# A change to a kernel

A Trainium2 kernel in raw Bass. Each change is traced through the code before it is run; then its result is given, and at the end why.

## The inputs

The reference program's inputs, by name, type and shape:

~~~text
dense_ctx: float32 [1024, 16]
ids: int32 [1024, 39]
tbl_0: float32 [1250, 16]
tbl_1: float32 [12500, 16]
tbl_2: float32 [125000, 16]
tbl_3: float32 [1000, 16]
tbl_4: float32 [125000, 16]
tbl_5: float32 [1250, 16]
tbl_6: float32 [125000, 16]
tbl_7: float32 [1250, 16]
tbl_8: float32 [125000, 16]
tbl_9: float32 [1000, 16]
tbl_10: float32 [125000, 16]
tbl_11: float32 [1250, 16]
tbl_12: float32 [125000, 16]
tbl_13: float32 [125000, 16]
tbl_14: float32 [1250, 16]
tbl_15: float32 [1250, 16]
tbl_16: float32 [125000, 16]
tbl_17: float32 [1000, 16]
tbl_18: float32 [125000, 16]
tbl_19: float32 [1000, 16]
tbl_20: float32 [12500, 16]
tbl_21: float32 [1000, 16]
tbl_22: float32 [1000, 16]
tbl_23: float32 [125000, 16]
tbl_24: float32 [1250, 16]
tbl_25: float32 [125000, 16]
tbl_26: float32 [125000, 16]
tbl_27: float32 [12500, 16]
tbl_28: float32 [1250, 16]
tbl_29: float32 [1000, 16]
tbl_30: float32 [1250, 16]
tbl_31: float32 [125000, 16]
tbl_32: float32 [125000, 16]
tbl_33: float32 [1250, 16]
tbl_34: float32 [1250, 16]
tbl_35: float32 [1000, 16]
tbl_36: float32 [12500, 16]
tbl_37: float32 [12500, 16]
tbl_38: float32 [1250, 16]
W_top1: float32 [208, 512]
b_top1: float32 [512]
W_top2: float32 [512, 256]
b_top2: float32 [256]
W_top3: float32 [256, 1]
L0_rec_W0: float32 [1521, 128]
L0_rec_W1: float32 [2496, 128]
~~~

## The kernel

This version passes the check below. Parts that the changes do not touch are left out, as marked.

~~~python
from contextlib import ExitStack
import numpy as np
import concourse.bass as bass
from concourse import mybir
ALU = mybir.AluOpType
ACT = mybir.ActivationFunctionType
AX = mybir.AxisListType
F32 = mybir.dt.float32
F32R = mybir.dt.float32r
BF16 = mybir.dt.bfloat16
I32 = mybir.dt.int32
P = 128
BATCH, FIELDS, DIM, MAPS = 1024, 39, 16, 128
NEXT = MAPS // 2
DENSE, TOP1, TOP2 = 16, 512, 256
BLOCKS = BATCH // P
QUARTERS = 4
TILES = BLOCKS * QUARTERS
DT = DIM // QUARTERS
BANK = 512
COLS = DT * P
PAIR = 2
WIDE = PAIR * COLS
SHIFTS = FIELDS // 2 + 1
# ... lines 25 to 65 stand in the diff
        if kind in TOWER and at < 0:
            kind = "-"
        layer = layer_of(kind)
        n = done.get((layer, at), 0)
        done[layer, at] = n + 1
        events.append((kind, at, PAIR * n))
# ... lines 72 to 88 stand in the diff
    for s in range(SHIFTS):
        for f in range(FIELDS):
            g = (f + s) % FIELDS
            a[s % REP * FIELDS + f, s // REP] = f * FIELDS + g
            if s:
# ... lines 94 to 107 stand in the diff
        for f in range(FIELDS):
            for g in {f, (f + s) % FIELDS}:
                fold[s % REP * FIELDS + f, s // REP, g] = -1 if s else 2
    return fold
def build(nc, ids, tables, sel_in, fold_in, w0a_in, w0b_in, w1_in, dense_in, top1_in, b1_in, top2_in, b2_in,
          top3_in, eye_in, out):
# ... lines 114 to 128 stand in the diff
        for kind, _, _ in events:
# ... lines 130 to 136 stand in the diff
    for e, (kind, tile, c) in enumerate(events):
# ... lines 138 to 151 stand in the diff
        n = upto[name][e] - back
        return None if n < 1 else upto[name].index(n)
    with ExitStack() as ctx:
        def sb(name, shape, dt=F32):
            return ctx.enter_context(nc.sbuf_tensor(name, shape, dt))
        def sem(name):
# ... lines 158 to 177 stand in the diff
        warm = sb("warm", [P, 1])
        feat_c = sb("feat_c", [P, P])
        feat_d = sb("feat_d", [P, P])
        act1 = sb("act1", [P, TOP1 // P, P])
        act2 = sb("act2", [P, TOP2 // P, P])
        top1 = sb("top1", [P, 2, TOP1])
        top2 = sb("top2", [P, TOP1 // P, TOP2])
        top3 = sb("top3", [P, TOP2 // P])
# ... lines 186 to 209 stand in the diff
        w_ready = sem("w_ready")
        sel_ready = sem("sel_ready")
        filled = sem("filled")
        copied = sem("copied")
        squared = sem("squared")
        multiplied = sem("multiplied")
# ... lines 216 to 222 stand in the diff
        direct_feats = sem("direct_feats")
        cur_feats = sem("cur_feats")
        top1_act = sem("top1_act")
        top2_act = sem("top2_act")
        y_ready = sem("y_ready")
        stored = sem("stored")
# ... lines 229 to 235 stand in the diff
                    slots_of(e, i)
# ... lines 237 to 250 stand in the diff
            return (e - head) // per_block, (e - head) % per_block
        @block.sync
# ... lines 253 to 275 stand in the diff
            def load_dense(b, i):
                src = dense_in[b] if isinstance(i, int) else dense_in[bass.ds(b + i, 1)].rearrange("a d n -> (a d) n")
# ... lines 278 to 300 stand in the diff
            sp.dma_start(b1[:], b1_in).then_inc(top_loaded, 16)
# ... lines 302 to 309 stand in the diff
            sp.dma_start(out, y_row[:, P:]).then_inc(stored, 16)
# ... lines 311 to 410 stand in the diff
                    dve.wait_ge(filled, through("fills", first["M", b - 1], i))
                dve.tensor_reduce(feat[lo:P, :], maps[lo:P, which].rearrange("p q (d b) -> p b (q d)", d=DT),
# ... lines 413 to 424 stand in the diff
                    if last["0", QUARTERS * c + QUARTERS - 1] + SUM_LAG == e:
                        sum_dims(0, feat_d, NEXT, c, i, direct_ready, direct_feats)
# ... lines 427 to 438 stand in the diff
            dve.wait_ge(sel_loaded, 32)
            dve.tensor_copy(sel[:].rearrange("p s m -> p (s m)"), stage_sel)
            dve.tensor_copy(eye[:], eye_f[:]).then_inc(sel_ready, 1)
# ... lines 442 to 488 stand in the diff
            def copy_y(e, b, i):
                at = (b + 1) * P + i * P
                to = y_row[:, at:at + P] if isinstance(i, int) else y_row[:, bass.ds(at, P)]
                act.copy(to, slot_of(e)[0:1, 1, 0:P]).then_inc(y_ready, 1)
            def tower(e, i):
                kind, b, _ = events[e]
                act.wait_ge(filled, through("fills", e, i))
                if kind == "M":
                    for m in range(TOP1 // P):
                        ins = act.activation(act1[:, m, :], slot_of(e)[:, 0, m * P:(m + 1) * P], ACT.Relu,
                                             bias=b1[:, m:m + 1])
                    ins.then_inc(top1_act, 1)
                    copy_y(e, b - 1, i)
                if kind == "N":
                    for m in range(TOP2 // P):
                        ins = act.activation(act2[:, m, :], slot_of(e)[:, 0, m * P:(m + 1) * P], ACT.Relu,
                                             bias=b2[:, m:m + 1])
                    ins.then_inc(top2_act, 1)
# ... lines 507 to 524 stand in the diff
            act.wait_ge(w_ready, 1)
            act.wait_ge(top_loaded, 5 * 16)
            timeline(act, slots_of)
        @block.tensor
        def _(pe):
            def third_layer(e, b, i):
                pe.wait_ge(top2_act, b + 2 + i)
                for q in range(TOP2 // P):
                    ins = pe.matmul(slot_of(e)[0:1, 1, 0:P], top3[:, q:q + 1], act2[:, q, :],
                                    start=(q == 0), stop=(q == TOP2 // P - 1))
                return ins
            def fill(e, i):
                kind, tile, c = events[e]
                was = user_before(e, "slots", SLOTS)
                if was is not None:
                    of, b = events[was][:2]
                    if of == "T":
# ... lines 542 to 555 stand in the diff
                    return
                if kind == "M":
                    third_layer(e, tile - 1, i)
                    pe.wait_ge(dense_loaded, 16 * (tile + 1) + i * 16)
                    pe.wait_ge(direct_feats, tile + 1 + i)
                    pe.wait_ge(cur_feats, tile + 1 + i)
                    for m in range(TOP1 // P):
                        for q, f in enumerate((feat_c, feat_d)):
                            ins = pe.matmul(to[:, 0, m * P:(m + 1) * P], top1[:, q, m * P:(m + 1) * P], f[:],
                                            start=(q == 0), stop=(q == 1))
                    ins.then_inc(filled, 1)
                    return
                if kind == "N":
                    pe.wait_ge(top1_act, tile + 1 + i)
                    for m in range(TOP2 // P):
                        for q in range(TOP1 // P):
                            ins = pe.matmul(to[:, 0, m * P:(m + 1) * P], top2[:, q, m * P:(m + 1) * P], act1[:, q, :],
                                            start=(q == 0), stop=(q == TOP1 // P - 1))
                    ins.then_inc(filled, 1)
                    return
                if kind == "T":
                    pe.wait_ge(split, 4 * (tile // QUARTERS) + 4 + i * 4)
                    flat = to[0:KR, 0, :].bitcast(BF16)
                    for d in range(DT):
# ... lines 580 to 636 stand in the diff
def kernel(**inputs):
    import concourse.bacc as bacc
    from concourse.bass_utils import run_bass_kernel_spmd
    nc = bacc.Bacc("TRN2", target_bir_lowering=False, num_devices=1)
    arrays = {}
    def given(name, a):
        a = np.ascontiguousarray(a)
        arrays[name] = a
        return nc.dram_tensor(name, a.shape, mybir.dt.from_np(a.dtype), kind="ExternalInput").ap()
    def rows_of(w, index):
        w = np.concatenate([w, np.zeros((1, w.shape[1]), w.dtype)])
        return w[index].reshape(index.shape[0], -1)
# ... lines 649 to 655 stand in the diff
    top1[:, 0] = t1[NEXT:NEXT + MAPS]
    top1[NEXT:, 1] = t1[0:NEXT]
    top1[0:DENSE, 1] = t1[NEXT + MAPS:]
# ... lines 659 to 665 stand in the diff
        given("w1_dram", rows_of(w1, w1_at)),
        given("dense_dram", np.asarray(inputs["dense_ctx"]).reshape(BLOCKS, P, DENSE).transpose(0, 2, 1)),
        given("top1_dram", top1),
        given("b1_dram", np.asarray(inputs["b_top1"]).reshape(-1, P).T),
        given("top2_dram", np.asarray(inputs["W_top2"]).reshape(-1, P, TOP2).transpose(1, 0, 2)),
        given("b2_dram", np.asarray(inputs["b_top2"]).reshape(-1, P).T),
        given("top3_dram", np.asarray(inputs["W_top3"]).reshape(-1, P).T),
        given("eye_dram", np.eye(P, dtype=np.float32)),
        nc.dram_tensor("y_dram", (1, BATCH), F32, kind="ExternalOutput").ap(),
# ... lines 675 to 677 left out
    return r.results[0]["y_dram"].reshape(BATCH, 1)
~~~

## The check

Each version is built for the chip and then run in the instruction-level simulator with its race detector on. The run must end, and the outputs must be finite and agree with the reference within bounds. A version can fail by a data race, a semaphore race, a deadlock, NaN or inf, wrong values, a read of memory that it has not written, or a refusal by the build. The simulator fills memory that was never written with NaN and refuses most reads of bytes that still belong to an earlier tile. The race detector takes semaphore waits and drains, with what follows from them, as order. Queue order serves between TensorE's matmuls and transposes, except in the row-tile case below; on another engine it does not order a compute instruction's write after an earlier compute instruction's read, whatever the distance. It also counts as data races, when nothing orders them, two engines on one PSUM bank and 32-partition quadrant, reads included; two matmuls from different row tiles of one tiling mode into one bank and quadrant; and two Pool instructions in which different Q7 cores both read or both write the same 16 partitions, the cores being counted from each operand's start partition. A wait on an engine's compute instruction covers its earlier compute instructions. Most reads of SBUF or PSUM bytes last written under another tensor's name are refused, padding included.

## Change 1, to the kernel above

~~~diff
--- before.py
+++ after.py
@@ -25,41 +25,47 @@
 REP = 3
 ROWS0 = REP * FIELDS
 CH0 = -(-SHIFTS // REP)
+PARTS = 3
+KR = PARTS * FIELDS
 CH1 = -(-FIELDS // 2)
-PARTS = 3
-SELS = CH0 + CH1
-STEPS0 = -(-CH0 // PAIR)
-BLOCK_EVENTS = ("1D01T0110110D11", "1D01101M011T0D11", "1DN0110110110D1T", "1D0110110110D1T")
-FIRST_EVENTS = ("1D1011010101D1T", "PDM0110101110D1T")
-LAST_EVENTS = ("1D0P1011011T0D1", "1D01101M1011T0D1", "1D01N1011011T0D1", "1101101101DT0D1",
-               "1D0P10110110TD1", "1D01101M10110TD1", "1D01NP01P01PT0D1", "1D0P10PP01PT0D1")
-AHEAD = {"1": 0, "P": 0, "D": 0, "0": 2, "Z": 2, "T": 3}
-LAYER0, LAYER1, TOWER = "0Z", "1PD", "MNY"
+FPAD = 2 * CH1
+TILE_EVENTS = "FF0F0F0F0FTFFFF"
+FIRST_EVENTS = "FFZFZFZFZFTFFFF"
+TOWER_AT = {1: (12, "M"), 2: (7, "N")}
+AHEAD = {"F": 0, "S": 0, "V": 0, "0": 1, "Z": 1, "T": 2}
+LAYER0, LAYER1, SPLITS, TOWER = "0Z", "FSV", "0ZSV", "MNY"
+HEAD_EVENTS = [("T", 0), ("T", 1)] + [("Z", 0)] * 4
+TAIL_EVENTS = [("-", None)] * 6 + [(k, BLOCKS - 1) for k in TOWER]
 RING = 4
-LOOK = 3
-PE_LOW_LAG = 1
-HEAD_EVENTS = [("T", 0), ("T", 1)] + [("Z", 0)] * STEPS0 + [("Z", 1)] * STEPS0 + [("T", 2)]
-TAIL_EVENTS = [("-", None)] * 6 + [(k, BLOCKS - 1) for k in TOWER]
-SLOTS = 3
-NBUF = 7
+XRING = 2
+SLOTS = 2
+NSPLIT = 4
 NSQ = 4
-NKEPT = 4
-STORE_LAG = 2
-LEAD = 5
+NPROD = 8
+FILL_LEAD = 3
+MULT_LEAD = 3
+ACT_LEAD = 2
+LOW_LEAD = 1
 LOW_LAG = 1
-RELU_LAG = 3
-HEAD_RELU_LAG = 1
+SPREAD_LEAD = 9
+STORE_LAG = 0
+RELU_LAG = 2
 SUM_LAG = RELU_LAG + 2
-GATHER_FIRST = 21
-FIRST_TABLES = 28
-GATHER_REST = 15
-SPLIT_AT = 18
-MOST = 36
+SPLIT_AT = 28
+GATHER_AT = 33
 def layer_of(kind):
     return "1" if kind in LAYER1 else "0" if kind in LAYER0 else kind
+def block_events():
+    tiles = []
+    for q in range(QUARTERS):
+        kinds = list(TILE_EVENTS)
+        if q in TOWER_AT:
+            at, kind = TOWER_AT[q]
+            kinds.insert(at, kind)
+        tiles.append("".join(kinds))
+    return tiles
 def plan():
     events, done = [], {}
-    tiles = FIRST_EVENTS + BLOCK_EVENTS[len(FIRST_EVENTS):] + BLOCK_EVENTS * (BLOCKS - 3) + LAST_EVENTS
     def add(kind, at):
         if kind in AHEAD and at >= TILES:
             return
@@ -72,17 +78,15 @@
     for kind, tile in HEAD_EVENTS:
         add(kind, tile)
     for t in range(TILES):
-        for kind in tiles[t]:
-            add(kind, t // QUARTERS - 1 if kind in TOWER else t + AHEAD[kind])
+        kinds = FIRST_EVENTS if t == 0 else block_events()[t % QUARTERS]
+        for kind in kinds:
+            if kind == "M" and t // QUARTERS > 0:
+                add("M", t // QUARTERS - 1)
+            else:
+                add(kind, t // QUARTERS - 1 if kind in TOWER else t + AHEAD[kind])
     for kind, b in TAIL_EVENTS:
         add(kind, b)
     return events
-def spread_steps():
-    found = set()
-    for kinds in FIRST_EVENTS + BLOCK_EVENTS + LAST_EVENTS:
-        steps = [k for k in kinds if k in LAYER1]
-        found |= {n for n, k in enumerate(steps) if k == "D"}
-    return sorted(found)
 def pairs():
     a = -np.ones((ROWS0, CH0), np.int64)
     b = -np.ones((ROWS0, CH0), np.int64)
@@ -94,14 +98,12 @@
                 b[s % REP * FIELDS + f, s // REP] = g * FIELDS + f
     return a, b
 def selections():
-    sel = np.zeros((PARTS, FIELDS, SELS, P), np.float32)
+    sel = np.zeros((PARTS, FIELDS, CH0, ROWS0), np.float32)
     for s in range(SHIFTS):
         for f in range(FIELDS):
             for g in (f, (f + s) % FIELDS):
                 sel[:, g, s // REP, s % REP * FIELDS + f] = 1
-    for f in range(FIELDS):
-        sel[:, f, CH0 + f // 2, f % 2 * NEXT:f % 2 * NEXT + NEXT] = 1
-    return sel.reshape(PARTS * FIELDS, SELS, P)
+    return sel.reshape(KR, CH0, ROWS0)
 def own_squares():
     fold = np.zeros((ROWS0, CH0, FIELDS), np.float32)
     for s in range(SHIFTS):
@@ -114,15 +116,11 @@
     events = plan()
     n_ev = len(events)
     head = len(HEAD_EVENTS)
-    per_block = sum(map(len, BLOCK_EVENTS))
+    per_block = sum(map(len, block_events()))
     block_at = [head + per_block * b for b in range(BLOCKS)]
-    KR = PARTS * FIELDS
-    SPREAD = spread_steps()
-    FIELDS_STEP = 2 * PAIR
-    NF = FIELDS_STEP * len(SPREAD)
-    assert all(step * FIELDS_STEP >= MOST or (step + 1) * FIELDS_STEP <= MOST for step in SPREAD)
-    counted = {"fills": "T1P" + LAYER0 + TOWER, "slots": "T1P" + LAYER0 + TOWER, "steps": LAYER0 + LAYER1,
-               "copies": "T", "steps0": LAYER0, "steps1": LAYER1, "kept": "PD", "low_v": "1Z", "low_p": "0PD"}
+    split_chunks = [c for c in range(0, CH1, PAIR) if any(k in "SV" and at == c for k, _, at in events)]
+    counted = {"fills": "T" + LAYER0 + TOWER, "slots": "T" + LAYER0 + TOWER, "copies": "T", "steps0": LAYER0,
+               "splits": SPLITS, "steps1": LAYER1, "native": "F", "rounds": "SV", "low_v": "ZV", "low_p": "0S"}
     upto = {}
     for name, kinds in counted.items():
         n, upto[name] = 0, []
@@ -130,7 +128,8 @@
             n += kind in kinds
             upto[name].append(n)
     a_block = {name: to[block_at[2]] - to[block_at[1]] for name, to in upto.items()}
-    assert not (a_block["slots"] % SLOTS or a_block["steps"] % NBUF or a_block["steps0"] % NSQ or a_block["kept"] % NKEPT)
+    assert not (a_block["slots"] % SLOTS or a_block["splits"] % NSPLIT or a_block["steps0"] % NSQ
+                or a_block["steps1"] % NPROD)
     def through(name, e, i):
         return upto[name][e] + i * a_block[name]
     first, last = {}, {}
@@ -138,14 +137,16 @@
         layer = layer_of(kind)
         first.setdefault((layer, tile), e)
         last[layer, tile] = e
-    first_spread = min(e for e, event in enumerate(events) if event[0] == "D")
-    last_spread = {tile: e for e, (kind, tile, _) in enumerate(events) if kind == "D"}
-    def buf(e):
-        return (upto["steps"][e] - 1) % NBUF
+    def opens(e):
+        return first[layer_of(events[e][0]), events[e][1]] == e
+    def closes(e):
+        return last[layer_of(events[e][0]), events[e][1]] == e
+    def prod(e):
+        return (upto["steps1"][e] - 1) % NPROD
+    def half(e):
+        return (upto["splits"][e] - 1) % NSPLIT
     def sq(e):
         return (upto["steps0"][e] - 1) % NSQ
-    def kept(e):
-        return (upto["kept"][e] - 1) % NKEPT
     def slot_of(e):
         return slot[(upto["slots"][e] - 1) % SLOTS]
     def user_before(e, name, back):
@@ -158,20 +159,22 @@
             return ctx.enter_context(nc.semaphore(name))
         ids_now = sb("ids_now", [P, FIELDS], I32)
         rows = sb("rows", [P, FIELDS * DIM])
-        rows_kept = sb("rows_kept", [P, DIM, NF])
-        xrows = sb("xrows", [NF, RING, COLS])
+        rows_kept = sb("rows_kept", [P, DIM, FPAD])
+        xrows = sb("xrows", [FPAD, XRING, COLS])
         rest = sb("rest", [P, DIM, FIELDS])
         parts = sb("parts", [P, DIM, PARTS, FIELDS], BF16)
         xparts = sb("xparts", [KR, RING, COLS], BF16)
-        hid = sb("hid", [P, RING, COLS])
         maps = sb("maps", [P, 2, QUARTERS, COLS])
         squares = sb("squares", [P, NSQ, WIDE])
-        products = sb("products", [P, NKEPT, WIDE])
-        zh = sb("zh", [P, NBUF, WIDE], F32R)
-        zl = sb("zl", [P, NBUF, WIDE], F32R)
-        wh = sb("wh", [P, SELS, MAPS], F32R)
-        wl = sb("wl", [P, SELS, MAPS], F32R)
-        sel = sb("sel", [KR, SELS, P], BF16)
+        products = sb("products", [P, NPROD, WIDE])
+        zh = sb("zh", [P, NSPLIT, WIDE], F32R)
+        zl = sb("zl", [P, NSPLIT, WIDE], F32R)
+        w0h = sb("w0h", [ROWS0, CH0, MAPS], F32R)
+        w0l = sb("w0l", [ROWS0, CH0, MAPS], F32R)
+        w1 = sb("w1", [P, CH1, MAPS])
+        w1h = sb("w1h", [P, CH1, MAPS], F32R)
+        w1l = sb("w1l", [P, CH1, MAPS], F32R)
+        sel = sb("sel", [KR, CH0, ROWS0], BF16)
         fold = sb("fold", [ROWS0, CH0, FIELDS])
         eye = sb("eye", [P, P], BF16)
         eye_f = sb("eye_f", [P, P])
@@ -186,24 +189,23 @@
         b1 = sb("b1", [P, TOP1 // P])
         b2 = sb("b2", [P, TOP2 // P])
         y_row = sb("y_row", [1, P + BATCH])
-        x_dram = nc.dram_tensor("x_dram", (RING, 2, NF // 2, COLS), F32, kind="Internal").ap()
-        stage_sel = maps[:].rearrange("p a q c -> p (a q c)")[0:KR, 0:SELS * P]
-        stage_w1 = squares[:].rearrange("p a c -> p (a c)")[:, 0:CH1 * MAPS]
-        stage_w0a = squares[:].rearrange("p a c -> p (a c)")[0:ROWS0, CH1 * MAPS:SELS * MAPS]
+        x_dram = nc.dram_tensor("x_dram", (RING, 2, CH1, COLS), F32, kind="Internal").ap()
+        stage_sel = maps[:].rearrange("p a q c -> p (a q c)")[0:KR, 0:CH0 * ROWS0]
+        stage_w0a = squares[:].rearrange("p a c -> p (a c)")[0:ROWS0, 0:CH0 * MAPS]
         stage_w0b = products[:, 0, 0:CH0 * MAPS][0:ROWS0]
         psum = ctx.enter_context(nc.psum_tensor("psum", [P, 8, BANK], F32))
         slot = [psum[:, PAIR * s:PAIR * s + PAIR, :] for s in range(SLOTS)]
-        acc = [psum[:, SLOTS * PAIR + s, :] for s in range(2)]
+        acc = [psum[:, 4 + s, :] for s in range(2)]
+        hid = psum[:, 6:8, :]
         ids_loaded = sem("ids_loaded")
-        w_loaded = sem("w_loaded")
+        w0_loaded = sem("w0_loaded")
+        w1_loaded = sem("w1_loaded")
         sel_loaded = sem("sel_loaded")
         top_loaded = sem("top_loaded")
-        gathered_most = sem("gathered_most")
         gathered = sem("gathered")
-        split_most = sem("split_most")
         split = sem("split")
         setup_v = sem("setup_v")
-        spread = [sem(f"spread{n}") for n in range(NKEPT)]
+        spread = [sem(f"spread{n}") for n in range(NPROD)]
         x_stored = [sem(f"x_stored{n}") for n in range(RING)]
         dense_loaded = sem("dense_loaded")
         folded = sem("folded")
@@ -216,7 +218,8 @@
         rounded = sem("rounded")
         low_v = sem("low_v")
         low_p = sem("low_p")
-        summed = sem("summed")
+        split_done = sem("split_done")
+        native_done = sem("native_done")
         hid_ready = sem("hid_ready")
         direct_ready = sem("direct_ready")
         cur_ready = sem("cur_ready")
@@ -229,7 +232,7 @@
         block = ctx.enter_context(nc.Block())
         loop_from, loop_to = 1, BLOCKS - 2
         def timeline(engine, slots_of):
-            for e in range(-max(LOOK, LEAD), block_at[loop_from]):
+            for e in range(-max(FILL_LEAD, SPREAD_LEAD), block_at[loop_from]):
                 slots_of(e, 0)
             with engine.Fori(0, loop_to - loop_from) as i:
                 for e in range(block_at[loop_from], block_at[loop_from + 1]):
@@ -237,14 +240,15 @@
             for e in range(block_at[loop_to], n_ev + SUM_LAG):
                 slots_of(e, 0)
         def wait_low(engine, e, i):
-            if events[e][0] in "1Z":
+            if events[e][0] in "ZV":
                 engine.wait_ge(low_v, through("low_v", e, i))
             else:
                 engine.wait_ge(low_p, through("low_p", e, i))
-        def spreads(e):
-            return sum(events[x][0] == "D" and kept(x) == kept(e) for x in range(e + 1))
-        def rows_in(b):
-            return 16 * (FIELDS * (b + 1) - MOST)
+        def wait_read(engine, e, i):
+            if events[e][0] == "F":
+                engine.wait_ge(native_done, through("native", e, i))
+            else:
+                wait_low(engine, e, i)
         def kind_of(e):
             return events[e][0] if 0 <= e < n_ev else None
         def place_of(e):
@@ -253,23 +257,20 @@
         def _(sp):
             def spread_x(e, i):
                 _, tile, c = events[e]
-                was = user_before(e, "kept", NKEPT)
+                was = user_before(e, "steps1", NPROD)
                 if was is not None:
-                    wait_low(sp, was, i)
-                if e == first_spread:
-                    sp.wait_ge(x_stored[0], 16)
-                row = FIELDS_STEP * SPREAD.index(c // PAIR)
-                for half in range(2):
-                    if half and e == last_spread[tile] and tile + 1 < TILES:
-                        sp.wait_ge(x_stored[(tile + 1) % RING], 16 * ((tile + 1) // RING + 1) + i * 16)
-                    src = x_dram[tile % RING, half, row // 2:row // 2 + PAIR, :]
-                    sp.dma_start(products[half * NEXT:half * NEXT + NEXT, kept(e), :].rearrange("p (n c) -> p n c", n=PAIR),
-                                 src.partition_broadcast(NEXT)).then_inc(spread[kept(e)], 16)
+                    wait_read(sp, was, i)
+                if opens(e):
+                    sp.wait_ge(x_stored[tile % RING], 16 * (tile // RING + 1) + i * 16)
+                for h in range(2):
+                    src = x_dram[tile % RING, h, c:c + PAIR, :]
+                    sp.dma_start(products[h * NEXT:h * NEXT + NEXT, prod(e), :].rearrange("p (n c) -> p n c", n=PAIR),
+                                 src.partition_broadcast(NEXT)).then_inc(spread[prod(e)], 16)
             def store_x(e, i):
                 tile = events[e][1]
                 sp.wait_ge(copied, through("copies", e, i))
                 sp.dma_start(x_dram[tile % RING].rearrange("h n c -> (h n) c"),
-                             xrows[:, tile % RING, :]).then_inc(x_stored[tile % RING], 16)
+                             xrows[:, tile % XRING, :]).then_inc(x_stored[tile % RING], 16)
             def load_ids(b, i):
                 src = ids[b] if isinstance(i, int) else ids[bass.ds(b + i, 1)].rearrange("a p f -> (a p) f")
                 sp.dma_start(ids_now[:], src).then_inc(ids_loaded, 16)
@@ -278,23 +279,23 @@
                 sp.dma_start(feat_d[0:DENSE, :], src).then_inc(dense_loaded, 16)
             def slots_of(e, i):
                 b, at = place_of(e)
-                if kind_of(e + LEAD) == "D":
-                    spread_x(e + LEAD, i)
                 if kind_of(e - STORE_LAG) == "T":
                     store_x(e - STORE_LAG, i)
-                if e >= head and at == GATHER_FIRST - 3 and b + 2 < BLOCKS:
-                    sp.wait_ge(gathered, rows_in(b + 1) + i * (16 * FIELDS))
+                if kind_of(e + SPREAD_LEAD) in tuple(LAYER1):
+                    spread_x(e + SPREAD_LEAD, i)
+                if e >= head and at == GATHER_AT - 3 and b + 2 < BLOCKS:
+                    sp.wait_ge(gathered, 16 * FIELDS * (b + 2) + i * (16 * FIELDS))
                     load_ids(b + 2, i)
                 if kind_of(e - 1) == "M" and events[e - 1][1] + 1 < BLOCKS:
                     sp.wait_ge(filled, through("fills", e - 1, i))
                     load_dense(events[e - 1][1] + 1, i)
             load_ids(0, 0)
-            sp.dma_start(stage_w0a, w0a_in).then_inc(w_loaded, 16)
-            sp.dma_start(stage_w0b, w0b_in).then_inc(w_loaded, 16)
-            sp.dma_start(fold[:], fold_in).then_inc(w_loaded, 16)
-            sp.dma_start(stage_w1, w1_in).then_inc(w_loaded, 16)
+            sp.dma_start(stage_w0a, w0a_in).then_inc(w0_loaded, 16)
+            sp.dma_start(stage_w0b, w0b_in).then_inc(w0_loaded, 16)
+            sp.dma_start(fold[:], fold_in).then_inc(w0_loaded, 16)
             sp.dma_start(stage_sel, sel_in).then_inc(sel_loaded, 16)
             sp.dma_start(eye_f[:], eye_in).then_inc(sel_loaded, 16)
+            sp.dma_start(w1[:].rearrange("p c m -> p (c m)"), w1_in).then_inc(w1_loaded, 16)
             sp.dma_start(top1[:], top1_in).then_inc(top_loaded, 16)
             sp.dma_start(top2[:], top2_in).then_inc(top_loaded, 16)
             sp.dma_start(top3[:], top3_in).then_inc(top_loaded, 16)
@@ -302,8 +303,7 @@
             sp.dma_start(b2[:], b2_in).then_inc(top_loaded, 16)
             sp.wait_ge(setup_v, 1)
             load_dense(0, 0)
-            sp.wait_ge(gathered_most, 16 * MOST)
-            sp.wait_ge(gathered, rows_in(0))
+            sp.wait_ge(gathered, 16 * FIELDS)
             load_ids(1, 0)
             timeline(sp, slots_of)
             sp.wait_ge(y_ready, BLOCKS + 1)
@@ -311,100 +311,85 @@
             sp.wait_ge(stored, 16)
         @block.gpsimd
         def _(pool):
-            def gather(f, signal):
+            def gather(f):
                 pool.indirect_dma_start(rows[:, f * DIM:(f + 1) * DIM], None, tables[f],
-                                        bass.IndirectOffsetOnAxis(ap=ids_now[:, f:f + 1], axis=0)).then_inc(signal, 16)
-            def gather_share(tables_, n, of):
-                k = len(tables_)
-                for f in tables_[k * n // of:k * (n + 1) // of]:
-                    gather(f, gathered)
+                                        bass.IndirectOffsetOnAxis(ap=ids_now[:, f:f + 1], axis=0)).then_inc(gathered, 16)
+            def gather_share(n, of):
+                for f in range(FIELDS * n // of, FIELDS * (n + 1) // of):
+                    gather(f)
+            def low0(e, i):
+                pool.wait_ge(squared, through("steps0", e, i))
+                w = COLS * min(PAIR, CH0 - events[e][2])
+                pool.tensor_tensor(zl[0:ROWS0, half(e), 0:w], squares[0:ROWS0, sq(e), 0:w],
+                                   zh[0:ROWS0, half(e), 0:w].bitcast(F32), ALU.subtract).then_inc(low_p, 1)
+            def low1(e, i):
+                pool.wait_ge(rounded, through("rounds", e, i))
+                pool.tensor_tensor(zl[:, half(e), :], products[:, prod(e), :], zh[:, half(e), :].bitcast(F32),
+                                   ALU.subtract).then_inc(low_p, 1)
+            tail = per_block - GATHER_AT
             def slots_of(e, i):
                 if e < 0:
                     return
                 b, at = place_of(e)
-                start = GATHER_FIRST if e >= head else per_block - head
-                if at == start and b + 2 < BLOCKS:
+                if kind_of(e + LOW_LEAD) == "0":
+                    low0(e + LOW_LEAD, i)
+                if kind_of(e + LOW_LEAD) == "S":
+                    low1(e + LOW_LEAD, i)
+                if e < head:
+                    return
+                if at == GATHER_AT and b + 2 < BLOCKS:
                     pool.wait_ge(ids_loaded, 16 * (b + 3) + i * 16)
-                    pool.wait_ge(split, 4 * (b + 1) + 2 + i * 4)
-                s = e - LOW_LAG
-                if kind_of(s) == "0":
-                    pool.wait_ge(squared, through("steps0", s, i))
-                    k, q, w = buf(s), sq(s), COLS * min(PAIR, CH0 - events[s][2])
-                    pool.tensor_tensor(zl[0:ROWS0, k, 0:w], squares[0:ROWS0, q, 0:w],
-                                       zh[0:ROWS0, k, 0:w].bitcast(F32), ALU.subtract).then_inc(low_p, 1)
-                if kind_of(s) in ("P", "D"):
-                    pool.wait_ge(rounded, through("steps1", s, i))
-                    pool.tensor_tensor(zl[:, buf(s), :], products[:, kept(s), :], zh[:, buf(s), :].bitcast(F32),
-                                       ALU.subtract).then_inc(low_p, 1)
-                if at >= start and b + 2 < BLOCKS:
-                    gather_share(range(FIRST_TABLES), at - start, per_block - start)
-                if at < GATHER_REST and 0 <= b < BLOCKS - 1:
-                    gather_share(range(FIRST_TABLES, FIELDS), at, GATHER_REST)
+                    pool.wait_ge(split, 4 * (b + 2) + i * 4)
+                if at >= GATHER_AT and b + 2 < BLOCKS:
+                    gather_share(at - GATHER_AT, tail + SPLIT_AT - 4)
+                if at < SPLIT_AT - 4 and 0 < b < BLOCKS - 1:
+                    gather_share(tail + at, tail + SPLIT_AT - 4)
             pool.wait_ge(ids_loaded, 16)
             for f in range(FIELDS):
-                gather(f, gathered_most if f < MOST else gathered)
+                gather(f)
+            pool.wait_ge(ids_loaded, 32)
+            pool.wait_ge(split, 4)
+            for f in range(FIELDS):
+                gather(f)
             timeline(pool, slots_of)
         @block.vector
         def _(dve):
             rows_df = rows[:].rearrange("p (f d) -> p d f", d=DIM)
-            def split_step(n, f0, f1):
-                src, left = rows_df[:, :, f0:f1], rest[:, :, f0:f1]
+            def split_step(n):
                 if n == 0:
-                    for k, step in enumerate(SPREAD):
-                        lo, hi = step * FIELDS_STEP, (step + 1) * FIELDS_STEP
-                        if f0 <= lo and hi <= f1:
-                            to = rows_kept[:].rearrange("p d (h n) -> p d n h", h=2)[:, :, k * PAIR:(k + 1) * PAIR, :]
-                            dve.tensor_copy(to, rows_df[:, :, lo:hi].rearrange("p d (n h) -> p d n h", h=2))
-                    return dve.tensor_copy(parts[:, :, 0, f0:f1], src)
+                    dve.tensor_copy(rows_kept[:, :, 0:FIELDS], rows_df)
+                    return dve.tensor_copy(parts[:, :, 0, :], rows_df)
                 if n == 1:
-                    return dve.tensor_tensor(left, src, parts[:, :, 0, f0:f1], ALU.subtract)
+                    return dve.tensor_tensor(rest[:], rows_df, parts[:, :, 0, :], ALU.subtract)
                 if n == 2:
-                    return dve.tensor_copy(parts[:, :, 1, f0:f1], left)
-                return dve.tensor_tensor(parts[:, :, 2, f0:f1], left, parts[:, :, 1, f0:f1], ALU.subtract)
-            def split_first_rows():
-                dve.wait_ge(gathered_most, 16 * MOST)
-                for n in range(4):
-                    if n > 0:
-                        dve.wait_ge(split_most, n)
-                    split_step(n, 0, MOST).then_inc(split_most, 1)
-                dve.wait_ge(gathered, rows_in(0))
-                for n in range(4):
-                    if n > 0:
-                        dve.wait_ge(split, n)
-                    split_step(n, MOST, FIELDS).then_inc(split, 1)
+                    return dve.tensor_copy(parts[:, :, 1, :], rest[:])
+                return dve.tensor_tensor(parts[:, :, 2, :], rest[:], parts[:, :, 1, :], ALU.subtract)
             def split_rows(n, b, i):
                 if n == 0:
-                    dve.wait_ge(gathered, rows_in(b) + i * (16 * FIELDS))
-                    dve.wait_ge(filled, through("fills", first["T", QUARTERS * b - 1], i))
+                    dve.wait_ge(gathered, 16 * FIELDS * (b + 1) + i * (16 * FIELDS))
+                    if b > 0:
+                        dve.wait_ge(filled, through("fills", first["T", QUARTERS * b - 1], i))
                 else:
                     dve.wait_ge(split, 4 * b + n + i * 4)
-                split_step(n, 0, FIELDS).then_inc(split, 1)
+                split_step(n).then_inc(split, 1)
             def multiply(e, i):
-                kind, tile, c = events[e]
-                if c == 0:
+                _, tile, _ = events[e]
+                if opens(e):
                     dve.wait_ge(hid_ready, tile + 1 + i * QUARTERS)
-                to = products[:, kept(e), :].rearrange("p (a b) -> p a b", a=PAIR)
-                if kind == "D":
-                    src = to
-                    dve.wait_ge(spread[kept(e)], 32 * spreads(e) + i * (32 * a_block["kept"] // NKEPT))
-                else:
-                    src = slot_of(e)
-                    dve.wait_ge(filled, through("fills", e, i))
-                    if kind == "1":
-                        to = src
-                    elif user_before(e, "kept", NKEPT) is not None:
-                        wait_low(dve, user_before(e, "kept", NKEPT), i)
-                dve.tensor_tensor(to, src, hid[:, tile % RING:tile % RING + 1, :].to_broadcast([P, PAIR, COLS]),
+                uses = sum(k in LAYER1 and prod(x) == prod(e) for x, (k, _, _) in enumerate(events[:e + 1]))
+                dve.wait_ge(spread[prod(e)], 32 * uses + i * (32 * a_block["steps1"] // NPROD))
+                to = products[:, prod(e), :].rearrange("p (a b) -> p a b", a=PAIR)
+                dve.tensor_tensor(to, to, hid[:, tile % 2:tile % 2 + 1, :].to_broadcast([P, PAIR, COLS]),
                                   ALU.mult).then_inc(multiplied, 1)
             def low0(e, i):
                 dve.wait_ge(squared, through("steps0", e, i))
                 w = COLS * min(PAIR, CH0 - events[e][2])
-                dve.tensor_tensor(zl[0:ROWS0, buf(e), 0:w], squares[0:ROWS0, sq(e), 0:w],
-                                  zh[0:ROWS0, buf(e), 0:w].bitcast(F32), ALU.subtract).then_inc(low_v, 1)
-            def low(e, i):
-                dve.wait_ge(rounded, through("steps1", e, i))
-                dve.tensor_tensor(zl[:, buf(e), :], slot_of(e).rearrange("p a b -> p (a b)"),
-                                  zh[:, buf(e), :].bitcast(F32), ALU.subtract).then_inc(low_v, 1)
+                dve.tensor_tensor(zl[0:ROWS0, half(e), 0:w], squares[0:ROWS0, sq(e), 0:w],
+                                  zh[0:ROWS0, half(e), 0:w].bitcast(F32), ALU.subtract).then_inc(low_v, 1)
+            def low1(e, i):
+                dve.wait_ge(rounded, through("rounds", e, i))
+                dve.tensor_tensor(zl[:, half(e), :], products[:, prod(e), :], zh[:, half(e), :].bitcast(F32),
+                                  ALU.subtract).then_inc(low_v, 1)
             def sum_dims(which, feat, lo, b, i, ready, feats):
                 dve.wait_ge(ready, QUARTERS * (b + 1) + i * QUARTERS)
                 if b > 0:
@@ -413,12 +398,12 @@
                                   AX.X, ALU.add).then_inc(feats, 1)
             def slots_of(e, i):
                 b, at = place_of(e)
-                if kind_of(e) in ("1", "P", "D"):
-                    multiply(e, i)
-                if kind_of(e - LOW_LAG) == "1":
-                    low(e - LOW_LAG, i)
-                if kind_of(e - LOW_LAG) == "Z":
-                    low0(e - LOW_LAG, i)
+                if kind_of(e + MULT_LEAD) in tuple(LAYER1):
+                    multiply(e + MULT_LEAD, i)
+                if kind_of(e + LOW_LEAD) == "Z":
+                    low0(e + LOW_LEAD, i)
+                if kind_of(e + LOW_LEAD) == "V":
+                    low1(e + LOW_LEAD, i)
                 if e >= head and b + 1 < BLOCKS and SPLIT_AT <= at < SPLIT_AT + 4:
                     split_rows(at - SPLIT_AT, b + 1, i)
                 for c in range(BLOCKS):
@@ -427,12 +412,11 @@
                     if last["1", QUARTERS * c + QUARTERS - 1] + SUM_LAG == e:
                         sum_dims(1, feat_c, 0, c, i, cur_ready, cur_feats)
             dve.memset(act2[:], 0.0).then_inc(top2_act, 1)
+            dve.memset(rows_kept[:], 0.0)
             dve.memset(feat_d[0:NEXT, :], 0.0).then_inc(setup_v, 1)
-            w0h = wh[0:ROWS0, 0:CH0, :].rearrange("p c m -> p (c m)")
-            w0l = wl[0:ROWS0, 0:CH0, :].rearrange("p c m -> p (c m)")
-            w1h = wh[:, CH0:SELS, :].rearrange("p c m -> p (c m)")
-            w1l = wl[:, CH0:SELS, :].rearrange("p c m -> p (c m)")
-            dve.wait_ge(w_loaded, 64)
+            w0h_flat = w0h[:].rearrange("p c m -> p (c m)")
+            w0l_flat = w0l[:].rearrange("p c m -> p (c m)")
+            dve.wait_ge(w0_loaded, 48)
             dve.tensor_tensor(stage_w0a, stage_w0a, stage_w0b, ALU.add).then_inc(setup_v, 1)
             dve.wait_ge(setup_v, 2)
             dve.tensor_scalar(stage_w0a, stage_w0a, 0.5, None, ALU.mult).then_inc(setup_v, 1)
@@ -442,47 +426,62 @@
             dve.wait_ge(folded, 1)
             dve.tensor_copy(stage_w0a[0:FIELDS, 0:MAPS], acc[0][0:FIELDS, 0:MAPS]).then_inc(setup_v, 1)
             dve.wait_ge(setup_v, 4)
-            dve.tensor_copy(w0h, stage_w0a)
-            dve.tensor_copy(w1h, stage_w1).then_inc(setup_v, 1)
-            dve.wait_ge(setup_v, 5)
-            dve.tensor_tensor(w0l, stage_w0a, w0h.bitcast(F32), ALU.subtract)
-            dve.tensor_tensor(w1l, stage_w1, w1h.bitcast(F32), ALU.subtract).then_inc(w_ready, 1)
-            split_first_rows()
+            dve.tensor_copy(w0h_flat, stage_w0a).then_inc(setup_v, 1)
+            dve.wait_ge(w1_loaded, 16)
+            for c in split_chunks:
+                dve.tensor_copy(w1h[:, c:c + PAIR, :], w1[:, c:c + PAIR, :]).then_inc(setup_v, 1)
+            dve.wait_ge(setup_v, 5 + len(split_chunks))
+            for c in split_chunks:
+                dve.tensor_tensor(w1l[:, c:c + PAIR, :], w1[:, c:c + PAIR, :], w1h[:, c:c + PAIR, :].bitcast(F32),
+                                  ALU.subtract)
+            dve.tensor_tensor(w0l_flat, stage_w0a, w0h_flat.bitcast(F32), ALU.subtract).then_inc(w_ready, 1)
+            for n in range(4):
+                split_rows(n, 0, 0)
             timeline(dve, slots_of)
         @block.scalar
         def _(act):
             def copy_out(e, i):
+                tile = events[e][1]
                 act.wait_ge(filled, through("fills", e, i))
+                if tile >= RING:
+                    act.wait_ge(filled, through("fills", last["0", tile - RING], i))
                 src = slot_of(e)[0:KR, 0, :].bitcast(BF16)[:, 0:COLS]
-                act.copy(xparts[:, events[e][1] % RING, :], src)
-                act.copy(xrows[:, events[e][1] % RING, :], slot_of(e)[0:NF, 1, :]).then_inc(copied, 1)
+                act.copy(xparts[:, tile % RING, :], src)
+                if tile >= XRING:
+                    n = (tile - XRING) // RING + 1
+                    act.wait_ge(x_stored[(tile - XRING) % RING], 16 * n + i * 16)
+                act.copy(xrows[:, tile % XRING, :], slot_of(e)[0:FPAD, 1, :]).then_inc(copied, 1)
             def square(e, i):
                 act.wait_ge(filled, through("fills", e, i))
                 was = user_before(e, "steps0", NSQ)
                 if was is not None:
                     wait_low(act, was, i)
-                if upto["steps"][e] > NBUF:
-                    act.wait_ge(summed, through("steps", e, i) - NBUF)
+                if upto["splits"][e] > NSPLIT:
+                    act.wait_ge(split_done, through("splits", e, i) - NSPLIT)
                 n = min(PAIR, CH0 - events[e][2])
                 src = slot_of(e)[0:ROWS0, 0:n, :].rearrange("p a b -> p (a b)")
                 act.activation(squares[0:ROWS0, sq(e), 0:n * COLS], src, ACT.Square)
-                act.activation(zh[0:ROWS0, buf(e), 0:n * COLS], src, ACT.Square).then_inc(squared, 1)
+                act.activation(zh[0:ROWS0, half(e), 0:n * COLS], src, ACT.Square).then_inc(squared, 1)
             def round_high(e, i):
                 act.wait_ge(multiplied, through("steps1", e, i))
-                if upto["steps"][e] > NBUF:
-                    act.wait_ge(summed, through("steps", e, i) - NBUF)
-                src = slot_of(e).rearrange("p a b -> p (a b)") if kind_of(e) == "1" else products[:, kept(e), :]
-                act.copy(zh[:, buf(e), :], src).then_inc(rounded, 1)
+                if upto["splits"][e] > NSPLIT:
+                    act.wait_ge(split_done, through("splits", e, i) - NSPLIT)
+                act.copy(zh[:, half(e), :], products[:, prod(e), :]).then_inc(rounded, 1)
             def relu0(tile, i):
-                a = acc[(tile + 1) % 2]
-                act.wait_ge(summed, through("steps", last["0", tile], i))
-                act.activation(hid[0:NEXT, tile % RING, :], a[0:NEXT], ACT.Relu)
-                act.activation(hid[NEXT:P, tile % RING, :], a[0:NEXT], ACT.Relu).then_inc(hid_ready, 1)
+                a = acc[tile % 2]
+                act.wait_ge(split_done, through("splits", last["0", tile], i))
+                if tile >= 2:
+                    act.wait_ge(multiplied, through("steps1", last["1", tile - 2], i))
+                act.activation(hid[0:NEXT, tile % 2, :], a[0:NEXT], ACT.Relu)
+                act.activation(hid[NEXT:P, tile % 2, :], a[0:NEXT], ACT.Relu).then_inc(hid_ready, 1)
                 if tile >= QUARTERS and tile % QUARTERS == 0:
                     act.wait_ge(direct_feats, tile // QUARTERS + i)
                 act.activation(maps[NEXT:P, 0, tile % QUARTERS, :], a[NEXT:P], ACT.Relu).then_inc(direct_ready, 1)
             def relu1(tile, i):
-                act.wait_ge(summed, through("steps", last["1", tile], i))
+                e = last["1", tile]
+                act.wait_ge(native_done, through("native", e, i))
+                if upto["rounds"][e]:
+                    act.wait_ge(split_done, through("splits", e, i))
                 if tile >= QUARTERS and tile % QUARTERS == 0:
                     act.wait_ge(cur_feats, tile // QUARTERS + i)
                 act.activation(maps[:, 1, tile % QUARTERS, :], acc[tile % 2], ACT.Relu).then_inc(cur_ready, 1)
@@ -507,18 +506,18 @@
                 if kind == "Y":
                     copy_y(e, b, i)
             def slots_of(e, i):
-                if kind_of(e) in ("1", "P", "D"):
-                    round_high(e, i)
-                if kind_of(e) in ("M", "N", "Y"):
-                    tower(e, i)
-                if kind_of(e) in ("0", "Z"):
-                    square(e, i)
-                if kind_of(e) == "T":
-                    copy_out(e, i)
+                if kind_of(e + ACT_LEAD) in ("S", "V"):
+                    round_high(e + ACT_LEAD, i)
+                if kind_of(e + ACT_LEAD) in ("M", "N", "Y"):
+                    tower(e + ACT_LEAD, i)
+                if kind_of(e + ACT_LEAD) in ("0", "Z"):
+                    square(e + ACT_LEAD, i)
+                if kind_of(e + ACT_LEAD) == "T":
+                    copy_out(e + ACT_LEAD, i)
                 for tile in range(TILES):
-                    if last["0", tile] + (RELU_LAG if last["0", tile] >= head else HEAD_RELU_LAG) == e:
+                    if last["0", tile] + RELU_LAG == e:
                         relu0(tile, i)
-                    if last["1", tile] + RELU_LAG == e:
+                    if last["1", tile] + RELU_LAG - 1 == e:
                         relu1(tile, i)
             act.wait_ge(sel_loaded, 32)
             act.activation(warm[:], eye_f[:, 0:1], ACT.Square)
@@ -542,14 +541,10 @@
                         pe.wait_ge(copied, through("copies", was, i))
                     elif of in LAYER0:
                         pe.wait_ge(squared, through("steps0", was, i))
-                    elif of == "P":
-                        pe.wait_ge(multiplied, through("steps1", was, i))
                     elif of == "M":
                         pe.wait_ge(y_ready, b + 1 + i)
-                    elif of == "N":
+                    else:
                         pe.wait_ge(top2_act, b + 2 + i)
-                    else:
-                        pe.wait_ge(low_v, through("low_v", was, i))
                 to = slot_of(e)
                 if kind == "Y":
                     third_layer(e, tile, i).then_inc(filled, 1)
@@ -580,57 +575,67 @@
                         src = parts[:, tile % QUARTERS * DT + d, :, :].rearrange("p r f -> p (r f)")
                         pe.transpose(flat[:, d * P:(d + 1) * P], src, eye[:])
                     for d in range(DT):
-                        ins = pe.transpose(to[0:NF, 1, d * P:(d + 1) * P],
+                        ins = pe.transpose(to[0:FPAD, 1, d * P:(d + 1) * P],
                                            rows_kept[:, tile % QUARTERS * DT + d, :], eye_f[:])
                     ins.then_inc(filled, 1)
                     return
-                if kind in LAYER0 and c == 0:
+                if opens(e):
                     pe.wait_ge(copied, through("copies", first["T", tile], i))
-                m, s, end = (ROWS0, c, CH0) if kind in LAYER0 else (P, CH0 + c, SELS)
-                for n in range(min(PAIR, end - s)):
-                    ins = pe.matmul(to[0:m, n, :], sel[:, s + n, 0:m], xparts[:, tile % RING, :], start=True, stop=True)
+                for n in range(min(PAIR, CH0 - c)):
+                    ins = pe.matmul(to[0:ROWS0, n, :], sel[:, c + n, :], xparts[:, tile % RING, :],
+                                    start=True, stop=True)
                 ins.then_inc(filled, 1)
-            def product(e, i, low):
+            def wait_acc(e, i):
+                kind, tile, _ = events[e]
+                if opens(e) and kind in LAYER0 and tile >= 2:
+                    pe.wait_ge(cur_ready, tile - 1 + i * QUARTERS)
+                if opens(e) and kind in LAYER1:
+                    pe.wait_ge(direct_ready, tile + 1 + i * QUARTERS)
+            def native(e, i):
+                _, tile, c = events[e]
+                wait_acc(e, i)
+                pe.wait_ge(multiplied, through("steps1", e, i))
+                for n in range(PAIR):
+                    ins = pe.matmul(acc[tile % 2], w1[:, c + n, :], products[:, prod(e), n * COLS:(n + 1) * COLS],
+                                    start=(opens(e) and n == 0), stop=(closes(e) and n == PAIR - 1))
+                ins.then_inc(native_done, 1)
+            def high(e, i):
                 kind, tile, c = events[e]
-                k = buf(e)
-                r, w, end = (ROWS0, c, CH0) if kind in LAYER0 else (P, CH0 + c, SELS)
-                a = acc[(tile + 1) % 2] if kind in LAYER0 else acc[tile % 2]
-                chunks = range(min(PAIR, end - w))
-                if low:
-                    wait_low(pe, e, i)
-                    for n in chunks:
-                        ins = pe.matmul(a, wh[0:r, w + n, :], zl[0:r, k, n * COLS:(n + 1) * COLS],
-                                        start=False, stop=(w + n == end - 1))
-                    ins.then_inc(summed, 1)
-                    return
-                if c == 0 and kind in LAYER0 and tile == 2:
-                    pe.wait_ge(direct_ready, 1)
-                if c == 0 and kind in LAYER0 and tile >= 3:
-                    pe.wait_ge(cur_ready, tile - 2 + i * QUARTERS)
-                if c == 0 and kind in LAYER1:
-                    pe.wait_ge(direct_ready, min(tile + 2, TILES) + i * QUARTERS)
+                wait_acc(e, i)
                 if kind in LAYER0:
                     pe.wait_ge(squared, through("steps0", e, i))
+                    r, end, hs, ls = ROWS0, CH0, w0h, w0l
                 else:
-                    pe.wait_ge(rounded, through("steps1", e, i))
+                    pe.wait_ge(rounded, through("rounds", e, i))
+                    r, end, hs, ls = P, CH1, w1h, w1l
+                for n in range(min(PAIR, end - c)):
+                    for w in (hs, ls):
+                        pe.matmul(acc[tile % 2], w[0:r, c + n, :], zh[0:r, half(e), n * COLS:(n + 1) * COLS],
+                                  start=(opens(e) and n == 0 and w is hs), stop=False)
+            def low(e, i):
+                kind, tile, c = events[e]
+                wait_low(pe, e, i)
+                r, end, hs = (ROWS0, CH0, w0h) if kind in LAYER0 else (P, CH1, w1h)
+                chunks = range(min(PAIR, end - c))
                 for n in chunks:
-                    for w_ in (wh, wl):
-                        pe.matmul(a, w_[0:r, w + n, :], zh[0:r, k, n * COLS:(n + 1) * COLS],
-                                  start=(c == 0 and n == 0 and w_ is wh), stop=False)
+                    ins = pe.matmul(acc[tile % 2], hs[0:r, c + n, :], zl[0:r, half(e), n * COLS:(n + 1) * COLS],
+                                    start=False, stop=(closes(e) and n == chunks[-1]))
+                ins.then_inc(split_done, 1)
             def slots_of(e, i):
-                if kind_of(e) in tuple(LAYER0 + LAYER1):
-                    product(e, i, low=False)
-                if kind_of(e + LOOK) in tuple("T1P" + LAYER0 + TOWER):
-                    fill(e + LOOK, i)
-                if kind_of(e - PE_LOW_LAG) in tuple(LAYER0 + LAYER1):
-                    product(e - PE_LOW_LAG, i, low=True)
+                if kind_of(e) == "F":
+                    native(e, i)
+                if kind_of(e) in tuple(SPLITS):
+                    high(e, i)
+                if kind_of(e + FILL_LEAD) in tuple("T" + LAYER0 + TOWER):
+                    fill(e + FILL_LEAD, i)
+                if kind_of(e - LOW_LAG) in tuple(SPLITS):
+                    low(e - LOW_LAG, i)
             pe.wait_ge(setup_v, 3)
             for c in range(CH0):
                 ins = pe.matmul(acc[0][0:FIELDS, 0:MAPS], fold[:, c, :], stage_w0a[:, c * MAPS:(c + 1) * MAPS],
                                 start=(c == 0), stop=(c == CH0 - 1))
             ins.then_inc(folded, 1)
             pe.wait_ge(sel_ready, 1)
-            pe.wait_ge(split_most, 4)
             pe.wait_ge(w_ready, 1)
             pe.wait_ge(top_loaded, 5 * 16)
             timeline(pe, slots_of)
@@ -649,7 +654,7 @@
     w0 = np.asarray(inputs["L0_rec_W0"])
     w1 = np.asarray(inputs["L0_rec_W1"])
     a, b = pairs()
-    w1_at = np.arange(CH1)[None, :] * P + np.arange(P)[:, None]
+    w1_at = (np.arange(CH1)[None, :] + CH1 * (np.arange(P)[:, None] // NEXT)) * NEXT + np.arange(P)[:, None] % NEXT
     w1_at[w1_at >= FIELDS * NEXT] = -1
     t1 = np.asarray(inputs["W_top1"])
     top1 = np.zeros((P, 2, TOP1), t1.dtype)
@@ -659,7 +664,7 @@
     args = [
         given("ids_dram", np.asarray(inputs["ids"]).reshape(BLOCKS, P, FIELDS)),
         [given(f"tbl_{f}_dram", np.asarray(inputs[f"tbl_{f}"])) for f in range(FIELDS)],
-        given("sel_dram", selections().reshape(PARTS * FIELDS, SELS * P)),
+        given("sel_dram", selections().reshape(KR, CH0 * ROWS0)),
         given("fold_dram", own_squares()),
         given("w0a_dram", rows_of(w0, a)),
         given("w0b_dram", rows_of(w0, b)),
~~~

### Trace

1. Hunks in the diff's order.
   - Constants: FPAD = 40, new event strings, `SPREAD_LEAD = 9`, `STORE_LAG = 0`, `FILL_LEAD = 3`, SLOTS 2, NPROD 8, NSPLIT 4, XRING 2.
   - `plan`: tiles from `block_events()`; `spread_steps` removed.
   - `selections`: only layer-0 columns, shape [117, 7, 117].
   - `build` counts: "splits", "native", "rounds"; helpers `opens`, `closes`, `prod`, `half`.
   - Buffers: `rows_kept`, `xrows`, `products`, `zh`/`zl`, separate w0 and w1 tensors; `hid` moves to PSUM banks 6 and 7, `acc` to 4 and 5.
   - Semaphores: `w0_loaded`, `w1_loaded`, eight `spread`, `split_done`, `native_done`; the `_most` pair and `summed` go.
   - `timeline` starts at -max(3, 9); `wait_read` is new.
   - sync queue: `spread_x`, `store_x`, order inside `slots_of`, load order.
   - gpsimd: gathers and low parts. vector: splits, multiply, weights. scalar: leads of 2, relu into PSUM. tensor: `native`, `high`, `low`.
   - Host: `w1_at` and `sel_dram`.

2. Event list. The head is e = 0 `T` tile 0, e = 1 `T` tile 1, e = 2 to 5 `Z` tile 0. FIRST_EVENTS "FFZFZFZFZFTFFFF" follows: e = 6 and 7 are `F` tile 0, e = 8 is `Z` tile 1, e = 16 is `T` tile 2. Each tile has ten `F` (c = 0 to 18, and CH1 = 20) and four layer-0 steps (c = 0, 2, 4, 6, and CH0 = 7). A full block has 4·15 + 2 = 62 events with 22 slots, 16 splits and 40 steps1; 22 % 2, 16 % 4 and 40 % 8 are all 0, so the asserts hold. No `S` or `V` is ever emitted, so `split_chunks` is empty.

3. Are the weights matched to the spread fields? `w1_at` puts field c + 20·(p // 64) on partition p. The store view "(h n) c" puts column h·20 + n at half h, so half h of chunk c carries field h·20 + c. Field 39 has index ≥ 2496, set to -1 (a zero row), and column 39 of `rows_kept` is zeroed by `dve.memset(rows_kept[:], 0.0)`. The values agree.

4. Does the sync queue's first pass run? The setup part first: `load_ids(0, 0)`, weight loads, `sp.wait_ge(setup_v, 1)` met by the vector memset, `sp.wait_ge(gathered, 16 * FIELDS)` met by the first 39 gathers, then `load_ids(1, 0)`. The gpsimd side waits `ids_loaded` 32, which that load brings, and `split` 4, which needs the first gathers. So SP enters `timeline` freely.

5. SP steps now run e = -9, -8, and so on. In each, `if kind_of(e - STORE_LAG) == "T": store_x(...)` is tested, then `if kind_of(e + SPREAD_LEAD) in tuple(LAYER1): spread_x(e + SPREAD_LEAD, i)`.
   - e = -9: `kind_of(-9)` is None; `kind_of(0)` is `T`, not in the layer. Nothing is issued.
   - e = -8: event 1 is `T`. Nothing. e = -7 to -4: events 2 to 5 are `Z`. Nothing.
   - e = -3: `kind_of(-3)` is None; `kind_of(6)` is `F`, so `spread_x(6, 0)` is called.
   
   Inside, `user_before(6, "steps1", 8)` has upto 1 - 8 = -7, hence None. `opens(6)` is true, because first["1", 0] = 6. The call emits `sp.wait_ge(x_stored[tile % RING], 16 * (tile // RING + 1) + i * 16)`, that is `x_stored[0]` ≥ 16.

6. Who raises `x_stored[0]`? Only the DMA in `store_x` increments it, for tiles 0, 4, 8 and so on. Tile 0's `T` is event 0, and with `STORE_LAG = 0` the store is issued at SP step e = 0, three steps after e = -3 on the same queue. Could another engine issue it? `store_x` is local to the sync function and its calls appear only in that `slots_of`. The wait blocks the issuing sequencer; the Trainium skill's DMA page says that semaphore waits happen on the issuing sequencer before dispatch. The store of tile 0 is therefore never issued, and SP waits on itself. The removed code used a special wait for the first spread with `LEAD = 5` and a longer head, so its lag arithmetic no longer applies here.

7. Does the stall reach the others? The first multiply is issued by vector at step 3 and waits `spread[0]` ≥ 32, which never comes. PE at step 6 runs `native(6)`, which waits `multiplied` 1. Scalar meets `relu0(0)` at step 7, still able to run. SP's closing waits on `y_ready` are never reached. The run cannot end.

8. Could something fail earlier? Space: the dominant buffers are products 32768, zh and zl 32768, w1 with its two parts 30720, maps and squares 16384 each; the whole list is about 176 KB of the roughly 208 KiB usable, so it fits. PSUM: slots take banks 0 to 3, acc 4 and 5, hid 6 and 7, eight in all. Operands: `multiply` reads one PSUM tensor (`hid`) and one SBUF tensor, which the PSUM page permits; gpsimd `low0` touches SBUF only; SP and gpsimd DMAs touch no PSUM.

9. Races before the stall? Fold writes acc[0], vector reads after `folded`, and PE's `high(2)` comes after `w_ready`. Fill of event 2 waits `copied` 1 and fill of event 3 waits `copied` 2, so slot banks are handed over in order. Fill 4 waits `squared` 1. `low(2)` at PE step 3 waits `low_v` 1, raised by vector at step 1. Squares as staging are rewritten by scalar only after `act.wait_ge(w_ready, 1)`. Gathers into `rows` for block 1 follow `split` 4. `relu0(0)` waits `split_done` 4 and reads bank 4. These orders hold by explicit waits.

10. Unwritten reads before the stall: w1h and w1l are never filled, yet no `S` or `V` reads them. `rows_kept` is written wholly before the transposes, which wait `split` 4. `xparts` tile 0 is read after `copied`.

11. Forecast: the certain fault is the SP self-wait at step -3, `x_stored[0]` ≥ 16 ahead of the only store that raises it. It holds on every schedule, since both sit on one in-order queue, and no race or refusal was found ahead of it. The run should end as a hang.

Verdict before the run: it deadlocks (chance of passing: 2 in 100).

### Result

The version deadlocked.

~~~text
DeadlockException: Deadlock detected!
simulate(): machine quiescent with 17 timeline(s) still parked — deadlock:
  core 0 I-1395: parked on SemWait { wait: SyncWait { sync_type: semaphore, id: 133, ant_name: Some("hid_ready"), wait_mode: sem_ge_imm, wait_value: Some(1), wait_reg: None }, receive_overhead_ns: 11 }
  core 0 I-1871: parked on SemWait { wait: SyncWait { sync_type: semaphore, id: 131, ant_name: Some("split_done"), wait_mode: sem_ge_imm, wait_value: Some(4), wait_reg: None }, receive_overhead_ns: 8 }
  core 0 I-2590: parked on SemWait { wait: SyncWait { sync_type: semaphore, id: 129, ant_name: Some("low_v"), wait_mode: sem_ge_imm, wait_value: Some(3), wait_reg: None }, receive_overhead_ns: 29 }
  core 0 I-69: parked on SemWait { wait: SyncWait { sync_type: semaphore, id: 116, ant_name: Some("x_stored0"), wait_mode: sem_ge_imm, wait_value: Some(16), wait_reg: None }, receive_overhead_ns: 0 }
  core 0 I-966: parked on SemWait { wait: SyncWait { sync_type: semaphore, id: 126, ant_name: Some("squared"), wait_mode: sem_ge_imm, wait_value: Some(9), wait_reg: None }, receive_overhead_ns: 35 }
[cut]
~~~

## Trying a fix

Two cycles show. `x_stored0` 16 is step 6's SP self-wait. The rest, missed by step 7, needs no SP. Vector, at its step 3, is parked in `multiply(6)` on `hid_ready` 1; `relu0(0)` is parked on `split_done` 4; tensor's `low(4)` is parked on `low_v` 3. That count comes from `low0(4)`, placed after `multiply(6)` in vector's step 3. Tensor would also reach `native(6)` before `low(5)`. `squared` 9 is Pool waiting downstream; the message is cut. The changed `HEAD_EVENTS` put the first `F` one event after the last `Z`. Vector needs a gap of 3, tensor 2, and `SPREAD_LEAD` 9 needs the `F` at event 9 so that tile 0's store comes first. Three idle head events supply all of these; moving only the store would leave the second cycle.

~~~diff
--- before.py
+++ after.py
@@ -35,5 +35,5 @@
 AHEAD = {"F": 0, "S": 0, "V": 0, "0": 1, "Z": 1, "T": 2}
 LAYER0, LAYER1, SPLITS, TOWER = "0Z", "FSV", "0ZSV", "MNY"
-HEAD_EVENTS = [("T", 0), ("T", 1)] + [("Z", 0)] * 4
+HEAD_EVENTS = [("T", 0), ("T", 1)] + [("Z", 0)] * 4 + [("-", None)] * 3
 TAIL_EVENTS = [("-", None)] * 6 + [(k, BLOCKS - 1) for k in TOWER]
 RING = 4
~~~

The first `F` becomes event 9. SP step 0 runs `store_x(0)` before `spread_x(9)`; vector reaches `multiply(9)` at step 6, after `low0(5)` at step 4; tensor runs `low(5)` at step 6, before `native(9)`. The tail already uses `-` events, no counted total changes, and `head` follows the list's length. Later tiles have a gap of 7 or more. The risk is a fault in the steady loop that the early stall hid; recounted buffer and slot waits hold, so passing is likely. Chance of passing: 77 in 100.

The patched version passed the check.

The run confirms that three idle head events remove both cycles; the patched version was not run on a chip. The patch cures the fault and keeps every lead. It gives up an immediate start: the first `F` moves from event 6 to 9, with three idle events between it and the head's `Z` steps. By the code, two idle events with `SPREAD_LEAD` at 8 would also serve; that was not run.

## Why change 1 failed

A wait must not stand, on one in-order queue, ahead of the instruction that raises its semaphore, directly or through other engines. The code's queue order and the Trainium skill's overview and DMA pages give this: own instruction streams, DMA waits on the issuing sequencer. The starting kernel had no multiply lead, and its first spread fell at step 7, after the store at step 2. A chip would hang too.

The trace in hindsight. The forecast of a hang was right, and steps 5 and 6 found one of its two cycles.

Step 7 is false in three places.
- "waits `spread[0]` ≥ 32": `multiply(6)` opens tile 0, so the wait on `hid_ready` comes first, and vector parks there.
- "PE at step 6 runs `native(6)`": PE parks in step 5, in `low(4)`.
- "`relu0(0)` at step 7, still able to run": of the four lows it needs, `low(2)` and `low(3)` alone complete.

So the second cycle, independent of sync, was missed. The event counts of step 2 stand: 22, 16 and 40 per block.

To carry over. When a change sets per-engine leads over an event list, write out each queue's first steps and check that no wait stands ahead of the instruction on that queue which, directly or through other engines, must raise it. After one cycle is found, check each other parked engine for its own.
